# Layer 0 aggregation phase: narrower value rows in fewer PSUM banks, with the one-hot and weight-copy work shared among the vector, scalar and GpSimd engines

A Trainium2 kernel in raw Bass, reviewed for correctness before it was run.

## The reference

~~~python
import numpy as np
import jax
import jax.numpy as jnp
def _softmax(x, axis=-1):
    return jax.nn.softmax(x, axis=axis)
def _gelu(x):
    return jax.nn.gelu(x, approximate=True)
def _silu(x):
    return jax.nn.silu(x)
def _sigmoid(x):
    return jax.nn.sigmoid(x)
def _layernorm(x, axis=-1, eps=1e-05):
    m = jnp.mean(x, axis=axis, keepdims=True)
    v = jnp.var(x, axis=axis, keepdims=True)
    return (x - m) / jnp.sqrt(v + eps)
def _scatter_add(tgt, idx, src, axis=0):
    return tgt.at[idx].add(src)
def _segment_sum(src, seg, n):
    return jax.ops.segment_sum(src, seg, n)
kernel_name = 'mk_gnn_preln_d2_gnn_r64_c96231'
def setup_inputs(seed: int=0):
    np.random.seed(seed)
    _w = jnp.asarray
    def _rec_inputs():
        import jax
        import jax.numpy as jnp
        _gk = jax.random.key(seed)
        x = -0.0003713 + 1 * jax.random.normal(jax.random.fold_in(_gk, 1), (3125, 64), jnp.float32)
        _s = jax.random.randint(jax.random.fold_in(_gk, 2), (25000,), 0, 3125, jnp.int32)
        _d = jax.random.randint(jax.random.fold_in(_gk, 3), (25000,), 0, 3125, jnp.int32)
        _loop = jnp.arange(3125, dtype=jnp.int32)
        src = jnp.concatenate([_s, _d, _loop])
        dst = jnp.concatenate([_d, _s, _loop])
        _o = jnp.argsort(dst, stable=True)
        src = src[_o]
        dst = dst[_o]
        edge_attr_8 = 0.000196303 + 1.00016 * jax.random.normal(jax.random.fold_in(_gk, 11), (53125, 8), jnp.float32)
        return (x, src, dst, edge_attr_8)
    x, src, dst, edge_attr_8 = _rec_inputs()
    def _L0_gnn_setup():
        import jax, jax.numpy as jnp
        import numpy as np
        E = 3125
        M = 50000
        IN_DIM = 64
        EMBED = 64
        H = 8
        D = EMBED // H
        def _segment_softmax(logits, index, num_segments):
            seg_max = jax.ops.segment_max(logits, index, num_segments=num_segments)
            seg_max = jnp.where(jnp.isfinite(seg_max), seg_max, 0.0)
            ex = jnp.exp(logits - seg_max[index])
            seg_sum = jax.ops.segment_sum(ex, index, num_segments=num_segments)
            return ex / (seg_sum[index] + 1e-16)
        key = jax.random.key(seed)
        ks = jax.random.split(key, 12)
        s = 1.0 / np.sqrt(IN_DIM)
        inp = {'edge_features': jax.random.normal(ks[0], (E, IN_DIM), dtype=jnp.float32), 'e2e': jax.random.randint(ks[1], (2, M), 0, E, dtype=jnp.int32), 'attn_bias': jax.random.normal(ks[2], (M, H), dtype=jnp.float32), 'Wq': jax.random.uniform(ks[3], (IN_DIM, EMBED), jnp.float32, -s, s), 'bq': jax.random.uniform(ks[4], (EMBED,), jnp.float32, -s, s), 'Wk': jax.random.uniform(ks[5], (IN_DIM, EMBED), jnp.float32, -s, s), 'bk': jax.random.uniform(ks[6], (EMBED,), jnp.float32, -s, s), 'Wv': jax.random.uniform(ks[7], (IN_DIM, EMBED), jnp.float32, -s, s), 'bv': jax.random.uniform(ks[8], (EMBED,), jnp.float32, -s, s), 'Wo': jax.random.uniform(ks[9], (EMBED, EMBED), jnp.float32, -s, s), 'bo': jax.random.uniform(ks[10], (EMBED,), jnp.float32, -s, s)}
        return inp
    _L0_gnn_all = _L0_gnn_setup()
    _L0_gnn_in = {k: v for k, v in _L0_gnn_all.items() if k in ('Wq', 'bq', 'Wk', 'bk', 'Wv', 'bv', 'Wo', 'bo')}
    del _L0_gnn_all
    def _L1_gnn_setup():
        import jax, jax.numpy as jnp
        import numpy as np
        N_NODES = 25000
        N_EDGES = 6250
        D_IN = 64
        D_MODEL = 128
        D_OUT = 64
        N_HEADS = 4
        N_LAYERS = 2
        def _layer_norm(x, scale, bias, eps=1e-06):
            mu = jnp.mean(x, axis=-1, keepdims=True)
            var = jnp.var(x, axis=-1, keepdims=True)
            return (x - mu) * jax.lax.rsqrt(var + eps) * scale + bias
        def _gt_layer(embeds, edge_index, qT, kT, vT, ln_scale, ln_bias):
            rows, cols = (edge_index[0], edge_index[1])
            nvar = embeds.shape[0]
            hd = D_MODEL // N_HEADS
            row_e = embeds[rows]
            col_e = embeds[cols]
            q = (row_e @ qT).reshape(-1, N_HEADS, hd)
            k = (col_e @ kT).reshape(-1, N_HEADS, hd)
            v = (col_e @ vT).reshape(-1, N_HEADS, hd)
            att = jnp.clip(jnp.einsum('ehd,ehd->eh', q, k), -10.0, 10.0)
            exp_att = jnp.exp(att)
            att_norm = jax.ops.segment_sum(exp_att, rows, num_segments=nvar)[rows]
            att = exp_att / (att_norm + 1e-08)
            res = (att[..., None] * v).reshape(-1, D_MODEL)
            agg = jax.ops.segment_sum(res, rows, num_segments=nvar)
            out = agg + embeds
            return _layer_norm(out, ln_scale, ln_bias)
        key = jax.random.key(seed)
        ks = jax.random.split(key, 12)
        glorot = jax.nn.initializers.glorot_uniform()
        inp = {'graph_node': jax.random.normal(ks[0], (N_NODES, D_IN), dtype=jnp.float32), 'edge_index': jax.random.randint(ks[1], (2, N_EDGES), 0, N_NODES, dtype=jnp.int64) if jax.config.jax_enable_x64 else jax.random.randint(ks[1], (2, N_EDGES), 0, N_NODES, dtype=jnp.int32), 'W_P_w': glorot(ks[2], (D_IN, D_MODEL), jnp.float32), 'W_P_b': jnp.zeros((D_MODEL,), jnp.float32), 'W_pos': jax.random.uniform(ks[3], (1, D_MODEL), jnp.float32, -0.02, 0.02), 'qT': glorot(ks[4], (N_LAYERS, D_MODEL, D_MODEL), jnp.float32), 'kT': glorot(ks[5], (N_LAYERS, D_MODEL, D_MODEL), jnp.float32), 'vT': glorot(ks[6], (N_LAYERS, D_MODEL, D_MODEL), jnp.float32), 'ln_scale': jnp.ones((N_LAYERS, D_MODEL), jnp.float32), 'ln_bias': jnp.zeros((N_LAYERS, D_MODEL), jnp.float32), 'inv_w': glorot(ks[7], (D_MODEL, D_OUT), jnp.float32), 'inv_b': jnp.zeros((D_OUT,), jnp.float32)}
        return inp
    _L1_gnn_all = _L1_gnn_setup()
    _L1_gnn_in = {k: v for k, v in _L1_gnn_all.items() if k in ('W_P_w', 'W_P_b', 'W_pos', 'qT', 'kT', 'vT', 'ln_scale', 'ln_bias', 'inv_w', 'inv_b')}
    del _L1_gnn_all
    return {'x': x, 'src': src, 'dst': dst, 'edge_attr_8': edge_attr_8, 'L0_gnn_Wq': _L0_gnn_in['Wq'], 'L0_gnn_bq': _L0_gnn_in['bq'], 'L0_gnn_Wk': _L0_gnn_in['Wk'], 'L0_gnn_bk': _L0_gnn_in['bk'], 'L0_gnn_Wv': _L0_gnn_in['Wv'], 'L0_gnn_bv': _L0_gnn_in['bv'], 'L0_gnn_Wo': _L0_gnn_in['Wo'], 'L0_gnn_bo': _L0_gnn_in['bo'], 'L1_gnn_W_P_w': _L1_gnn_in['W_P_w'], 'L1_gnn_W_P_b': _L1_gnn_in['W_P_b'], 'L1_gnn_W_pos': _L1_gnn_in['W_pos'], 'L1_gnn_qT': _L1_gnn_in['qT'], 'L1_gnn_kT': _L1_gnn_in['kT'], 'L1_gnn_vT': _L1_gnn_in['vT'], 'L1_gnn_ln_scale': _L1_gnn_in['ln_scale'], 'L1_gnn_ln_bias': _L1_gnn_in['ln_bias'], 'L1_gnn_inv_w': _L1_gnn_in['inv_w'], 'L1_gnn_inv_b': _L1_gnn_in['inv_b']}
def reference(x, src, dst, edge_attr_8, L0_gnn_Wq, L0_gnn_bq, L0_gnn_Wk, L0_gnn_bk, L0_gnn_Wv, L0_gnn_bv, L0_gnn_Wo, L0_gnn_bo, L1_gnn_W_P_w, L1_gnn_W_P_b, L1_gnn_W_pos, L1_gnn_qT, L1_gnn_kT, L1_gnn_vT, L1_gnn_ln_scale, L1_gnn_ln_bias, L1_gnn_inv_w, L1_gnn_inv_b):
    import jax
    import jax.numpy as jnp
    def _L0_gnn_ref(edge_features, e2e, attn_bias, Wq, bq, Wk, bk, Wv, bv, Wo, bo):
        import jax, jax.numpy as jnp
        import numpy as np
        E = 3125
        M = 50000
        IN_DIM = 64
        EMBED = 64
        H = 8
        D = EMBED // H
        def _segment_softmax(logits, index, num_segments):
            seg_max = jax.ops.segment_max(logits, index, num_segments=num_segments)
            seg_max = jnp.where(jnp.isfinite(seg_max), seg_max, 0.0)
            ex = jnp.exp(logits - seg_max[index])
            seg_sum = jax.ops.segment_sum(ex, index, num_segments=num_segments)
            return ex / (seg_sum[index] + 1e-16)
        src_e, dst_e = (e2e[0], e2e[1])
        scale = D ** (-0.5)
        q = (edge_features @ Wq + bq).reshape(E, H, D)
        k = (edge_features @ Wk + bk).reshape(E, H, D)
        v = (edge_features @ Wv + bv).reshape(E, H, D)
        q_dst = q[dst_e]
        k_src = k[src_e]
        logits = jnp.sum(q_dst * k_src, axis=-1) * scale
        logits = logits + attn_bias
        attn = _segment_softmax(logits, dst_e, E)
        msg = v[src_e] * attn[..., None]
        out = jax.ops.segment_sum(msg, dst_e, num_segments=E)
        out = out.reshape(E, EMBED)
        return out @ Wo + bo
    def _L1_gnn_ref(graph_node, edge_index, W_P_w, W_P_b, W_pos, qT, kT, vT, ln_scale, ln_bias, inv_w, inv_b):
        import jax, jax.numpy as jnp
        import numpy as np
        N_NODES = 25000
        N_EDGES = 6250
        D_IN = 64
        D_MODEL = 128
        D_OUT = 64
        N_HEADS = 4
        N_LAYERS = 2
        def _layer_norm(x, scale, bias, eps=1e-06):
            mu = jnp.mean(x, axis=-1, keepdims=True)
            var = jnp.var(x, axis=-1, keepdims=True)
            return (x - mu) * jax.lax.rsqrt(var + eps) * scale + bias
        def _gt_layer(embeds, edge_index, qT, kT, vT, ln_scale, ln_bias):
            rows, cols = (edge_index[0], edge_index[1])
            nvar = embeds.shape[0]
            hd = D_MODEL // N_HEADS
            row_e = embeds[rows]
            col_e = embeds[cols]
            q = (row_e @ qT).reshape(-1, N_HEADS, hd)
            k = (col_e @ kT).reshape(-1, N_HEADS, hd)
            v = (col_e @ vT).reshape(-1, N_HEADS, hd)
            att = jnp.clip(jnp.einsum('ehd,ehd->eh', q, k), -10.0, 10.0)
            exp_att = jnp.exp(att)
            att_norm = jax.ops.segment_sum(exp_att, rows, num_segments=nvar)[rows]
            att = exp_att / (att_norm + 1e-08)
            res = (att[..., None] * v).reshape(-1, D_MODEL)
            agg = jax.ops.segment_sum(res, rows, num_segments=nvar)
            out = agg + embeds
            return _layer_norm(out, ln_scale, ln_bias)
        embeds = graph_node @ W_P_w + W_P_b + W_pos
        for l in range(N_LAYERS):
            embeds = _gt_layer(embeds, edge_index, qT[l], kT[l], vT[l], ln_scale[l], ln_bias[l])
        return embeds @ inv_w + inv_b
    edge_index = jnp.stack([src, dst])
    h = jnp.maximum(_layernorm(x, axis=-1), 0.0)
    x = x + _L0_gnn_ref(h, edge_index, edge_attr_8, L0_gnn_Wq, L0_gnn_bq, L0_gnn_Wk, L0_gnn_bk, L0_gnn_Wv, L0_gnn_bv, L0_gnn_Wo, L0_gnn_bo)
    h = jnp.maximum(_layernorm(x, axis=-1), 0.0)
    x = x + _L1_gnn_ref(h, edge_index, L1_gnn_W_P_w, L1_gnn_W_P_b, L1_gnn_W_pos, L1_gnn_qT, L1_gnn_kT, L1_gnn_vT, L1_gnn_ln_scale, L1_gnn_ln_bias, L1_gnn_inv_w, L1_gnn_inv_b)
    return x
_drawn_inputs = setup_inputs
def setup_inputs(seed=0):
    import zlib
    import numpy as np
    out = dict(_drawn_inputs(seed))
    spreads = {'L1_gnn_W_P_b': (0.0, 0.1),
     'L1_gnn_ln_scale': (1.0, 0.2),
     'L1_gnn_ln_bias': (0.0, 0.1),
     'L1_gnn_inv_b': (0.0, 0.1)}
    factors = {'L0_gnn_Wq': 6.327,
     'L0_gnn_bq': 8.0,
     'L0_gnn_Wk': 5.882,
     'L0_gnn_bk': 8.0,
     'L1_gnn_W_pos': 3.035}
    for name, (base, spread) in spreads.items():
        noise = np.random.default_rng([zlib.crc32(name.encode()), seed]).standard_normal(out[name].shape)
        drawn = base * np.exp(spread * noise) if base else spread * noise
        out[name] = jnp.asarray(drawn.astype(out[name].dtype))
    for name, factor in factors.items():
        out[name] = (out[name] * factor).astype(out[name].dtype)
    return out
~~~

## The kernel before

This version passed the check below.

Parts that the change does not touch are left out, as marked.

~~~python
import itertools
from contextlib import ExitStack
import concourse.bass as bass
from concourse import mybir
P = 128
N = 3125
E = 53125
D0, H0 = 64, 8
DM, H1 = 128, 4
LAYERS = 2
NB = -(-N // P)
NPAD = NB * P
TG = 4
SLOTS = 4
RING = 10
LEAD = 4
HI = 32
W0P = 2 + H0
VW0 = 96
PB = 512 // VW0
NP = -(-NB // PB)
BIG = 1.0e38
CB = 4
EC = -(-E // P)
TAIL = E - (EC - 1) * P
EG = 4
NEG = EC // EG
QUAD = 4
SIZES = [1, 1, 2, 2, 3] + [QUAD] * 23 + [2, 1]
ENDS = list(itertools.accumulate(SIZES))
NQ = len(SIZES)
T = 440
NG = T // TG
BC = 8
FAR = -1000
WHOLE = 1.5 * 2 ** 23
CLAMPED = "the vector engine clamps the block numbers to the last block"
PC = EC // 4
STEPS = 3
CG = EC // EG
INV = 2
FREE = 68
HEAD = 8
AHEAD = 4
LATE = 72
LOW = 2048
C = -(-NB // CB)
OWN = [(c, range(c * CB, min(c * CB + CB, NB))) for c in range(C)]
FIRST = [OWN[C - 1]] + OWN[:C - 1]
assert (2 + AHEAD) * EG * P // 2 <= (NP - 1) * T
assert NB % CB == 1 and N % P and ENDS[-1] == NEG and NPAD - N < P
assert T * P + P > E + NB * (P - 1) and T % BC == 0 and BC % TG == 0
assert EC % 4 == 0 and PC % EG == 0 and T * (LOW - 1) < 1 << 24 and NPAD * P < LOW * LOW and T <= 512
def turned_groups(g):
    per, first = 4 * (2 * NB + 1) // STEPS // 4, 4 * NG // 4
    at = lambda n: min(CG, max(0, (n - per) * CG // (first - per - 3)))
    return range(at(g), at(g + 1))
assert turned_groups(NG - 4).stop == CG and 4 <= INV * EG // 2
assert all(m // (PC // EG) < (g + 1) * STEPS // (2 * NB + 1) for g in range(NG) for m in turned_groups(g))
def build(nc, x, src, dst, edge_attr, wq, bq, wk, bk, wv, bv, wo, bo, wp, wpb, wpos, qT, kT, vT,
          ln_scale, ln_bias, inv_w, inv_b, out):
    f32, i32, f16, bf16 = mybir.dt.float32, mybir.dt.int32, mybir.dt.float16, mybir.dt.bfloat16
    ALU = mybir.AluOpType
    ACT = mybir.ActivationFunctionType
    AX = mybir.AxisListType
    ds = bass.ds
    ctx = ExitStack()
    with ctx:
        def sb(name, shape, dt=f32):
            return ctx.enter_context(nc.sbuf_tensor(name, shape, dt))
        def dram(name, shape, dt=f32):
            return nc.dram_tensor(name, shape, dt, kind="Internal").ap()
        def sem(name):
            return ctx.enter_context(nc.semaphore(name))
        def sems(name, n):
            return [sem(f"{name}{k}") for k in range(n)]
        sorted_d = dram("sorted_d", [P * T, W0P])
        segT0_d = dram("segT0_d", [T, P], bf16)
        segT1_d = dram("segT1_d", [T, P], bf16)
# ... lines 80 to 83 left out
        ones_below = sb("ones_below", [P, 2 * P])
        ones, below = ones_below[:, 0:P], ones_below[:, P:2 * P]
        above = sb("above", [P, P])
        after = sb("after", [P, P])
        iota = sb("iota", [P, P])
        iota16 = sb("iota16", [P, P], f16)
        ones16 = sb("ones16", [P, P], f16)
        node = sb("node", [P, 1])
        S0 = sb("S0", [P, T, W0P])
        rows0 = sb("rows0", [P, EC], i32)
        gate0 = sb("gate0", [P, T + 1])
        blk_bc = gate0[:, 0:T]
        seg0 = sb("seg0", [P, T])
        tiles = sb("tiles", [P, T], i32)
        blk0, off0, blk1 = tiles[0:1, :], tiles[32:33, :], tiles[64:65, :]
# ... lines 99 to 121 left out
                    ap = ap.rearrange("p (a b c) -> p a b c", a=shape[0], b=shape[1])
                return ap
            return take
        take = taker(arena, 18944)
        src1, dst1 = take(EC, dt=i32), take(EC, dt=i32)
        digit_i = take(EC, dt=i32)
        khi, klo = take(EC, dt=f16), take(EC, dt=f16)
        keyc = take(EC)
        A16 = take(2, EG, HI, dt=f16)
        B16 = take(2, EG, P, dt=f16)
        AT = take(2, EG, P)[0:HI]
        diag = take(2 * EG, P, dt=f16)
        zeros16 = take(P, dt=f16)
        Hs = take(2, P + 3)[0:HI]
        more = take(2 * QUAD * EG * 3).rearrange("p (q c k) -> p q c k", q=2, k=3)
        scr, scr2 = take(2, 2, 2 * P), take(2, 2, P)
        rank, first = take(QUAD, EG), take(QUAD, EG)
        place, ratio, lane = (take(QUAD * EG) for _ in range(3))
        cnt, incl, seed = take(P)[0:HI], take(P)[0:HI], take(P)[0:HI]
        look = take(4)[0:HI]
        tiles_i = take(2, dt=i32)[0:HI, 0:1]
        tiles_f, ends0 = (take(1)[0:HI] for _ in range(2))
        ge0_all = take(T)
        ge0, klo_f = ge0_all[0:HI], ge0_all[:, 0:EC]
        step0_all = take(NP - 1, T)
        step0 = step0_all[32:33]
        near_low = step0_all.rearrange("p a b -> p (a b)")[:, 0:(2 + AHEAD) * EG * P // 2].bitcast(f16).rearrange(
            "p (b j e) -> p b j e", b=2 + AHEAD, j=EG)
        near16, low16 = near_low[:, 0:2, :, :], near_low[:, 2:2 + AHEAD, :, :]
        high16 = take(AHEAD, EG, HI, dt=f16)
        attr = work[:, P:P + EC * H0].rearrange("p (a b) -> p a b", a=EC)
        kvst = attr.rearrange("p a b -> p (a b)")[:, 0:NB * 2 * D0].rearrange("p (a b) -> p a b", a=NB)
        take = taker(arena, 0)
        hs_early, sq_early = take(NB, D0), take(NB, D0)
        take = taker(arena, FREE * TG * D0)
        blk_f = take(EC, dt=f16)
        tot1, cnt1, end1, base1, ge1 = take(NB), take(NB), take(NB), take(NB), take(T)[0:NB]
        cnt1_i = take(NB, dt=i32)
        sel1, endp1 = take(NB)[0:NB], take(2)[0:NB, 0:1]
        word_i = take(EC, dt=i32)
        A1 = take(NB, EC, dt=f16)
        M1 = take(NB, PC)
        place1 = take(EC, dt=i32)
        place_f = take(EC)
        ones1 = take(PC)
        digit1 = take(PC, dt=i32)
        values = arena[:, 0:T * D0].rearrange("p (t c) -> p t c", c=D0)
        segT = arena[:, T * D0:T * D0 + 256].bitcast(bf16).rearrange("p (a e) -> p a e", a=4)[0:T // 4]
        take = taker(arena, 0)
# ... lines 171 to 176 left out
        hs, sq = take(NB, D0), take(NB, D0)
        more_kv = [take(TG, 2 * DM) for _ in range(RING - SLOTS)]
        diff = work[:, 0:P]
        take = taker(work, 0)
        RT = take(2, TG * P)
# ... lines 182 to 186 left out
        take = taker(work, 2 * TG * P + 4 * BC * P // 2 + 2 * TG * DM)
        vw0 = take(2, TG, VW0)
        take = taker(work, 2 * TG * P + 4 * BC * P // 2 + 2 * TG * DM)
        lanes = take(2 * INV, EG, P, dt=f16)
# ... lines 191 to 203 left out
        eps = sb("eps", [P, 1])
        kv = sb("kv", [P, SLOTS, TG, 2 * DM])
        ring = [kv[:, n, :, :] for n in range(SLOTS)] + more_kv
        kv_flat = kv[:, :, :, :].rearrange("p a b c -> p (a b c)")
        hT = kv_flat[0:D0 + 2, 0:NPAD]
        near = SLOTS * TG * 2 * D0
        kv_near = kv_flat[:, 0:near].rearrange("p (a b c) -> p a b c", a=SLOTS, b=TG)
        take = taker(kv_flat, near)
        stairs = take(INV, EG, T, dt=f16)
# ... lines 213 to 215 left out
        R = sb("R", [P, SLOTS, TG, P])
# ... lines 217 to 223 left out
        CH = NB * H0 // 2
# ... lines 225 to 230 left out
        PS = ctx.enter_context(nc.psum_tensor("PS", [P, 8 * 512], f32))
# ... lines 232 to 286 left out
        s_ts = sem("s_ts")
        s_pj = sem("s_pj")
        s_pjs = sem("s_pjs")
        s_tab0 = sem("s_tab0")
        s_t0 = sem("s_t0")
        s_t0s = sem("s_t0s")
        s_t0d = sem("s_t0d")
        s_gate = sem("s_gate")
        s_RT0 = sem("s_RT0")
        s_qe0 = sem("s_qe0")
        s_prod0 = sem("s_prod0")
        s_red0 = sem("s_red0")
        s_lg0 = sem("s_lg0")
        s_vc = sem("s_vc")
        s_ends_l = sem("s_ends_l")
        s_line = sem("s_line")
        s_lines = sem("s_lines")
        s_link = sem("s_link")
        s_carry = sem("s_carry")
        s_carries = sem("s_carries")
        s_shift = sem("s_shift")
        s_ex = sem("s_ex")
        s_clear0 = sem("s_clear0")
        s_R0 = sem("s_R0")
        s_vw0 = sem("s_vw0")
        s_wb = sem("s_wb")
        s_sum0 = sem("s_sum0")
        s_o = sem("s_o")
        s_rows = sem("s_rows")
        s_xb = sem("s_xb")
        s_out = sem("s_out")
        s_S1 = sem("s_S1")
        s_seg1 = sem("s_seg1")
        s_t1 = sem("s_t1")
        s_t1s = sem("s_t1s")
        s_t1d = sem("s_t1d")
        s_eT = sem("s_eT")
        s_eTs = sem("s_eTs")
        s_en = sem("s_en")
        s_emb = sem("s_emb")
        s_pq = sem("s_pq")
        s_qkv = sem("s_qkv")
        s_tab1 = sem("s_tab1")
        s_clear = sem("s_clear")
        s_dist1 = sem("s_dist1")
        s_R1 = sem("s_R1")
        s_RT1 = sem("s_RT1")
        s_qe1 = sem("s_qe1")
        s_prod1 = sem("s_prod1")
# ... lines 336 to 346 left out
        s_add = sem("s_add")
        s_kv0 = sems("s_kv0_", SLOTS)
        s_kv1 = sems("s_kv1_", RING)
        s_segb0 = sems("s_segb0_", 4)
# ... lines 351 to 363 left out
        H = banks[0][0:HI, 0:P]
        KEYS = [banks[2 + n][:, 0:2 * P] for n in range(2)]
        LOOK = [banks[4 + n][:, 0:2 * (P + 3)].rearrange("p (j e) -> p j e", j=2) for n in range(2)]
        ATP = banks[6].bitcast(f16)[0:HI, 0:EG * P].rearrange("p (j e) -> p j e", j=EG)
        STARTS = banks[7][0:HI, 0:1]
        BLOCKS0 = banks[7][:, 0:T]
        SPAN = banks[7][0:1, 480:480 + HI]
        COUNTS, BEFORE = banks[7][:, 0:NB], banks[7][:, 32:32 + NB]
        BLOCKS1 = banks[7][:, 0:T]
        def loads_sync(sp):
            most = (EC - 1) * P
            sp.wait_ge(s_tail, 1)
            for to, at in ((src1, src), (dst1, dst)):
                sp.dma_start(to[:, 0:EC - 1], at[0:most].rearrange("(p t) -> p t", p=P)).then_inc(s_ends, 16)
                sp.dma_start(to[0:TAIL, EC - 1:EC], at[most:E].rearrange("(p t) -> p t", t=1)
                             ).then_inc(s_ends, 16)
            load_x(sp)
            sp.dma_start(attr[:, 0:EC - 1, :], edge_attr[0:most].rearrange("(p t) h -> p t h", p=P)
                         ).then_inc(s_attr, 16)
            sp.dma_start(attr[0:TAIL, EC - 1, :], edge_attr[most:E]).then_inc(s_attr, 16)
            load_weights(sp)
            sp.wait_ge(s_pat, 1)
            sp.dma_start(sorted_d.rearrange("(p t) w -> p t w", p=P), S0[:, :, :]).then_inc(s_fill, 16)
        def sorted_sync(sp):
            sp.wait_ge(s_sc0, 16 * EC)
            sp.wait_ge(s_tab0, 16 * C)
            rows = sorted_d.rearrange("(p t) w -> p t w", p=P)
            sp.dma_start(S0[:, 0:HEAD * TG, :], rows[:, 0:HEAD * TG, :]).then_inc(s_head, 16)
            sp.dma_start(S0[:, HEAD * TG:T, :], rows[:, HEAD * TG:T, :]).then_inc(s_S, 16)
        iota_h = iota16[:, 0:HI].unsqueeze(1).to_broadcast([P, EG, HI])
        iota_l = iota16[:, :].unsqueeze(1).to_broadcast([P, EG, P])
        def highs(to, g):
# ... lines 396 to 413 left out
        def payload_gpsimd(gp):
# ... lines 415 to 417 left out
            nc.gpsimd.tensor_scalar(S0[:, 0:EC, 0:1], dst1.unsqueeze(2), 1.0, None, ALU.add)
            nc.gpsimd.tensor_copy(S0[:, 0:EC, 1:2].bitcast(i32), src1.unsqueeze(2)).then_inc(s_pay, 1)
            nc.gpsimd.tensor_copy(S0[:, 0:EC - 1, 2:W0P], attr[:, 0:EC - 1, :])
            nc.gpsimd.tensor_copy(S0[0:TAIL, EC - 1, 2:W0P], attr[0:TAIL, EC - 1, :]).then_inc(s_paya, 1)
        def sort_vector(dve):
            for g in range(NEG):
# ... lines 424 to 478 left out
        def rows_vector(dve, q):
            n, last = SIZES[q] * EG, ENDS[q] * EG
            recip, rest, starts = (more[:, q % 2, 0:n, k] for k in range(3))
            at, share, ln = place[:, 0:n], ratio[:, 0:n], lane[:, 0:n]
            dve.wait_ge(s_first, last // 2)
            vstep(nc.vector.tensor_tensor(at, rank.rearrange("p a b -> p (a b)")[:, 0:n],
                                          first.rearrange("p a b -> p (a b)")[:, 0:n], ALU.add))
# ... lines 486 to 488 left out
            vstep(nc.vector.scalar_tensor_tensor(ln, ln, -WHOLE, rest, ALU.add, ALU.mult))
            nc.vector.tensor_tensor(rows0[:, last - n:last], ln, at, ALU.add).then_inc(s_row, 1)
            dve.wait_ge(s_row, q + 1)
        def tables0_vector(dve):
# ... lines 493 to 505 left out
        def sort_tensor(pe):
# ... lines 507 to 531 left out
            for g in range(NEG):
                b = g % 2
                if g == LATE + 1:
                    nc.tensor.matmul(SPAN, look[:, 1:2], ident[0:HI, 0:HI], start=True, stop=True)
                    pe.wait_ge(s_ge0, 1)
                    nc.tensor.matmul(BLOCKS0, ones[0:HI, :], ge0, start=True, stop=True).then_inc(s_blk0, 1)
                pe.wait_ge(s_ats, g + 1)
                for k in range(EG // 2):
# ... lines 540 to 555 left out
        def lows_scalar(act):
            act.wait_ge(s_key, 1)
            for k in range(NEG // 3):
# ... lines 559 to 565 left out
                nc.scalar.activation(near16[:, k % 2, :, :], near16[:, k % 2, :, :], ACT.Relu, scale=-1.0,
                                     bias=ones[:, 0:1]).then_inc(s_low, 1)
        def sort_scalar(act):
            act.wait_ge(s_key, 1)
# ... lines 570 to 574 left out
            def transposed(g, b):
                act.wait_ge(s_at, g + 1)
                nc.scalar.copy(AT[:, b, :, :], ATP).then_inc(s_ats, 1)
            def table(n, slot):
                act.wait_ge(s_h, n)
                nc.scalar.copy(Hs[:, slot, 0:P], H).then_inc(s_hs, 1)
            for u in range(EG // 2):
                diagonals(u)
# ... lines 583 to 595 left out
        def scatter0_gpsimd(gp, q):
            gp.wait_ge(s_row, q + 1)
            for c in range((ENDS[q] - SIZES[q]) * EG, ENDS[q] * EG):
# ... lines 599 to 602 left out
                gp.indirect_dma_start(
                    out=sorted_d, out_offset=bass.IndirectOffsetOnAxis(ap=rows0[0:n, c:c + 1], axis=0),
                    in_=S0[0:n, c, :], in_offset=None).then_inc(s_sc0, 16)
        def scatters_gpsimd(gp):
            gp.wait_ge(s_fill, 16)
# ... lines 608 to 681 left out
        STAIRS = [banks[2 + n][:, 0:T] for n in range(2)]
# ... lines 683 to 714 left out
        def group_tensor(pe):
# ... lines 716 to 718 left out
            pe.wait_ge(s_ge1, 1)
            nc.tensor.matmul(BLOCKS1, ones[0:NB, :], ge1, start=True, stop=True).then_inc(s_blk1, 1)
        s_g = sem("s_g")
        gcount = [0]
        def gstep(ins):
            gcount[0] += 1
            ins.then_inc(s_g, 1)
            nc.gpsimd.wait_ge(s_g, gcount[0])
        def constants_gpsimd(gp):
            kw = dict(allow_small_or_imprecise_dtypes=True)
            nc.gpsimd.memset(src1[:, EC - 1:EC], NPAD)
            nc.gpsimd.memset(dst1[:, EC - 1:EC], NPAD).then_inc(s_tail, 1)
            nc.gpsimd.memset(xs[:, NB - 1:NB, :], 0.0).then_inc(s_zero, 1)
            nc.gpsimd.iota(diff, [[1, P]], base=0, channel_multiplier=-1, **kw)
            nc.gpsimd.iota(iota[:, :], [[1, P]], base=0, channel_multiplier=0, **kw)
            nc.gpsimd.iota(iota16[:, :], [[1, P]], base=0, channel_multiplier=0, **kw)
            nc.gpsimd.iota(iota_t, [[1, T]], base=0, channel_multiplier=0, **kw).then_inc(s_const, 1)
            nc.gpsimd.memset(eps[:, :], 1e-6).then_inc(s_zero, 1)
            gp.wait_ge(s_key, 1)
            gstep(nc.gpsimd.memset(S0[:, :, :], 0.0))
            nc.gpsimd.memset(S0[:, :, 0:1], float(FAR)).then_inc(s_pat, 1)
        def constants_vector(dve):
            nc.vector.memset(ones, 1.0)
# ... lines 742 to 817 left out
        def project0_scalar(act):
            act.wait_ge(s_paya, 1)
            for b in range(NB):
                act.wait_ge(s_pj, b + 1)
                nc.scalar.copy(q0[:, b, :], banks[b % 4][:, 0:D0])
                nc.scalar.copy(kvst[:, b, :], banks[b % 4][:, D0:3 * D0]).then_inc(s_pjs, 1)
        def tables0_sync(sp):
            for c, own in OWN:
# ... lines 826 to 828 left out
        def gather0_gpsimd(gp):
            gp.wait_ge(s_tab0, 16 * C)
            gp.wait_ge(s_head, 16)
            for g in range(NG):
# ... lines 833 to 836 left out
                for j in range(TG):
                    t = g * TG + j
                    gp.indirect_dma_start(
                        out=kv_near[:, g % SLOTS, j, :], out_offset=None, in_=kv0_d,
                        in_offset=bass.IndirectOffsetOnAxis(ap=S0[:, t, 1:2].bitcast(i32), axis=0)
                    ).then_inc(s_kv0[g % SLOTS], 16)
        def seg0_vector(dve):
            dve.wait_ge(s_head, 16)
            dve.wait_ge(s_S, 16)
            nodes = S0[:, :, 0:1].rearrange("p t w -> p (t w)")
            nc.vector.tensor_tensor(seg0[:, :], nodes, blk_bc, ALU.subtract).then_inc(s_seg0, 1)
            dve.wait_ge(s_seg0, 1)
            vstep(nc.vector.tensor_tensor(gate0[:, 1:T], nodes[:, 1:T], nodes[:, 0:T - 1], ALU.is_equal))
# ... lines 850 to 870 left out
        def a_vector(dve):
            def one_hot_t(g):
# ... lines 873 to 876 left out
                nc.vector.tensor_scalar(RT[:, g % 2, :], segb[:, u % 4, at:at + TG * P], node[:, 0:1], None,
                                        ALU.is_equal).then_inc(s_RT0, 1)
            one_hot_t(0)
            dve.wait_ge(s_span, 1)
            load_spans()
            for g in range(NG):
                if g + 1 < NG:
                    one_hot_t(g + 1)
                dve.wait_ge(s_kv0[g % SLOTS], 16 * TG * (g // SLOTS + 1))
                dve.wait_ge(s_qe0, g + 1)
                since(dve, s_red0, g - 1)
                nc.vector.tensor_tensor(prod[:, g % 2, :, 0:D0], kv_near[:, g % SLOTS, :, 0:D0],
                                        banks[g % 2][:, 0:TG * D0].rearrange("p (j c) -> p j c", j=TG),
                                        ALU.mult).then_inc(s_prod0, 1)
# ... lines 891 to 895 left out
                dve.wait_ge(s_red0, g + 1)
                at = S0[:, g * TG:(g + 1) * TG, 2:W0P]
                nc.vector.scalar_tensor_tensor(
                    at, red[:, g % 2, :].rearrange("p (j h) -> p j h", j=TG), (D0 // H0) ** -0.5, at,
# ... lines 900 to 904 left out
                if g == NG - 3:
                    turned_vector(dve)
        def load_tensor(table, g, most):
            _, got = nc.values_load_multi_w_load_instructions(
                table[:, g * TG:(g + 1) * TG], min_val=0, max_val=most, engines=[mybir.EngineType.PE],
                skip_runtime_bounds_check_because=CLAMPED)
            return got
# ... lines 912 to 925 left out
        def a_scalar(act):
            for g in range(NG):
                act.wait_ge(s_kv0[g % SLOTS], 16 * TG * (g // SLOTS + 1))
                nc.scalar.copy(values[:, g * TG:(g + 1) * TG, :], kv_near[:, g % SLOTS, :, D0:2 * D0]).then_inc(s_vc, 1)
                for m in turned_groups(g):
                    stairs_scalar(act, m)
        LGT = S0[:, :, 2:W0P].rearrange("p t h -> p h t")
        places0 = []
        def load_spans():
            _, got = nc.values_load_multi_w_load_instructions(
                span0[0:1, 0:NB + 1], min_val=0, max_val=T, engines=[mybir.EngineType.DVE])
            places0.extend(got)
        def runs(source_f, source_b):
            for h in range(H0):
                nc.vector.tensor_tensor_scan(fwd[:, h, 1:T + 1], gate0[:, 0:T], source_f[:, h, :], -BIG, ALU.min,
                                             ALU.max)
                done = nc.vector.tensor_tensor_scan(bwd[:, h, T:0:-1], gate0[:, T:0:-1], source_b[:, h, ::-1], -BIG,
                                                    ALU.min, ALU.max)
            vstep(done)
        def max_vector(dve):
            dve.wait_ge(s_vc, NG)
            dve.wait_ge(s_gate, 1)
            dve.wait_ge(s_lg0, NG)
            for n in range(2):
                nc.vector.memset(banks[n], 0.0)
            nodes = S0[:, :, 0:1].rearrange("p t w -> p w t")
            for line in (fwd, bwd):
                nc.vector.tensor_copy(line[:, H0:H0 + 1, 1:T + 1], nodes)
                nc.vector.memset(line[:, :, 0:1], -BIG)
                nc.vector.memset(line[:, :, T + 1:T + 2], -BIG)
            runs(LGT, LGT)
            for b in range(NB):
                nc.vector.tensor_copy(chunk_f[:, :, b:b + 1], fwd[:, :, ds(places0[b + 1], 1)])
                done = nc.vector.tensor_copy(chunk_b[:, :, b:b + 1], bwd[:, :, ds(places0[b] + 1, 1)])
            done.then_inc(s_ends_l, 1)
            dve.wait_ge(s_ends_l, 1)
            vstep(nc.vector.tensor_tensor(whole, chunk_f[:, H0, :], chunk_b[:, H0, :], ALU.is_equal))
            vstep(nc.vector.tensor_scalar(whole, whole, 2 * BIG, -BIG, ALU.mult, ALU.add))
            nc.vector.tensor_copy(whole_h, whole.unsqueeze(1).to_broadcast([P, H0, NB]))
            dve.wait_ge(s_line, 1)
            vstep(nc.vector.tensor_tensor(meets, chunk_b[:, H0, :], banks[6][:, 0:NB], ALU.is_equal))
            vstep(nc.vector.tensor_scalar(meets, meets, 2 * BIG, -BIG, ALU.mult, ALU.add))
            nc.vector.tensor_copy(meets_h, meets.unsqueeze(1).to_broadcast([P, H0, NB])).then_inc(s_link, 1)
            dve.wait_ge(s_lines, 2)
            nc.vector.memset(banks[4], 0.0).then_inc(s_clear0, 1)
            last_f, first_b, one, joined = (lines[:, k, :, :] for k in range(4))
            vstep(nc.vector.tensor_tensor(link, one, joined, ALU.min))
            for k in range(2):
                done = nc.vector.tensor_tensor_scan(last_f[:, k, :], link[:, k, :], last_f[:, k, :], -BIG,
                                                    ALU.min, ALU.max)
            vstep(done)
            nc.vector.memset(link[:, :, P - 1:P], -BIG)
            vstep(nc.vector.tensor_tensor(link[:, :, 0:P - 1], one[:, :, 0:P - 1], joined[:, :, 1:P], ALU.min))
            for k in range(2):
                done = nc.vector.tensor_tensor_scan(first_b[:, k, ::-1], link[:, k, ::-1], first_b[:, k, ::-1], -BIG,
                                                    ALU.min, ALU.max)
            vstep(done)
            nc.vector.memset(carry[:, 0, :, 0:1], -BIG)
            nc.vector.memset(carry[:, 1, :, P - 1:P], -BIG)
            nc.vector.tensor_tensor(carry[:, 0, :, 1:P], joined[:, :, 1:P], last_f[:, :, 0:P - 1], ALU.min)
            nc.vector.tensor_tensor(carry[:, 1, :, 0:P - 1], joined[:, :, 1:P], first_b[:, :, 1:P],
                                    ALU.min).then_inc(s_carry, 1)
            dve.wait_ge(s_carries, 1)
            into = banks[5][:, 0:2 * NB * H0].rearrange("p (k h b) -> p k h b", k=2, h=H0)
            for b in range(NB):
                at = fwd[:, 0:H0, ds(places0[b] + 1, 1)]
                vlag(nc.vector.tensor_tensor(at, at, into[:, 0, :, b:b + 1], ALU.max))
                at = bwd[:, 0:H0, ds(places0[b + 1], 1)]
                vlag(nc.vector.tensor_tensor(at, at, into[:, 1, :, b:b + 1], ALU.max))
# ... lines 995 to 1007 left out
                        done = nc.tensor.transpose(bank[0:CH, (n * 2 + k) * P:(n * 2 + k + 1) * P],
                                                   flat[:, k * CH:(k + 1) * CH], ident[:, :])
                return done
            turn(banks[7], (chunk_f, chunk_b)).then_inc(s_turn, 1)
            pe.wait_ge(s_link, 1)
            turn(banks[4], (whole_h, meets_h)).then_inc(s_turn, 1)
            pe.wait_ge(s_carry, 1)
            for k in range(2):
                for a in range(2):
                    done = nc.tensor.transpose(banks[5][:, (k * 2 + a) * CH:(k * 2 + a + 1) * CH], carry[:, k, a, :],
                                               ident[0:CH, 0:CH])
            done.then_inc(s_carries, 1)
        def max_scalar(act):
            for n in range(2):
                act.wait_ge(s_turn, n + 1)
                nc.scalar.copy(lines[:, 2 * n:2 * n + 2, :, :],
                               banks[(7, 4)[n]][0:CH, :].rearrange("p (k a e) -> p k a e", k=2, a=2)
                               ).then_inc(s_lines, 1)
            act.wait_ge(s_shift, 1)
            at = S0[:, :, 2:W0P]
            nc.scalar.activation(at, at, ACT.Exp).then_inc(s_ex, 1)
            act.wait_ge(s_ex, 1)
        def b_vector(dve):
            dve.wait_ge(s_ex, 1)
            vstep(nc.vector.memset(vw0[:, :, :, D0 + H0:VW0], 0.0))
            for g in range(NG):
                since(dve, s_sum0, g - SLOTS + 1)
                for j in range(TG):
                    t = g * TG + j
                    done = nc.vector.tensor_scalar(R[:, g % SLOTS, j, :], iota[:, :], seg0[:, t:t + 1], None,
                                                   ALU.is_equal)
                done.then_inc(s_R0, 1)
                since(dve, s_sum0, g - 1)
                nc.vector.tensor_tensor(
                    vw0[:, g % 2, :, 0:D0].rearrange("p j (h d) -> p j h d", h=H0),
                    values[:, g * TG:(g + 1) * TG, :].rearrange("p j (h d) -> p j h d", h=H0),
                    S0[:, g * TG:(g + 1) * TG, 2:W0P].unsqueeze(3).to_broadcast([P, TG, H0, D0 // H0]),
                    ALU.mult).then_inc(s_vw0, 1)
        def b_scalar(act):
            for g in range(NG):
                since(act, s_sum0, g - 1)
                nc.scalar.copy(vw0[:, g % 2, :, D0:D0 + H0], S0[:, g * TG:(g + 1) * TG, 2:W0P]).then_inc(s_wb, 1)
        def b_tensor(pe):
            pe.wait_ge(s_clear0, 1)
            for g in range(NG):
                places = load_tensor(off0, g, NP * 512 - VW0)
                pe.wait_ge(s_R0, g + 1)
                pe.wait_ge(s_vw0, g + 1)
                pe.wait_ge(s_wb, g + 1)
                for j in range(TG):
                    done = nc.tensor.matmul(PS[:, ds(places[j], VW0)], R[:, g % SLOTS, j, :], vw0[:, g % 2, j, :],
                                            start=False, stop=True, skip_group_check=True)
                done.then_inc(s_sum0, 1)
        PARTS = [(banks[n][:, 0:(min(n * PB + PB, NB) - n * PB) * VW0].rearrange("p (b c) -> p b c", c=VW0),
                  n * PB, min(n * PB + PB, NB)) for n in range(NP)]
        def out0_vector(dve):
            dve.wait_ge(s_sum0, NG)
            for sums, lo, hi in PARTS:
                done = nc.vector.tensor_scalar(rden[:, lo:hi, :], sums[:, :, D0:D0 + H0], 1e-16, None, ALU.add)
            vstep(done)
            flat = rden[:, :, :].rearrange("p b h -> p (b h)")
            vstep(nc.vector.reciprocal(flat, flat))
            for sums, lo, hi in PARTS:
                done = nc.vector.tensor_tensor(
                    hs[:, lo:hi, :].rearrange("p b (h d) -> p b h d", h=H0),
                    sums[:, :, 0:D0].rearrange("p b (h d) -> p b h d", h=H0),
                    rden[:, lo:hi, :].unsqueeze(3).to_broadcast([P, hi - lo, H0, D0 // H0]), ALU.mult)
            done.then_inc(s_hn, 1)
            for g in range(4):
                lo, hi = g * 7, min(g * 7 + 7, NB)
                dve.wait_ge(s_o, g + 1)
                vstep(nc.vector.tensor_tensor(
                    xs[:, lo:hi, :], xs[:, lo:hi, :],
                    banks[g][:, 0:(hi - lo) * D0].rearrange("p (b c) -> p b c", c=D0), ALU.add))
        def ones_gpsimd(gp):
            gp.wait_ge(s_shift, 1)
            nc.gpsimd.memset(hT[D0:D0 + 2, :], 1.0).then_inc(s_rows, 1)
        def out_tensor(pe):
            pe.wait_ge(s_rows, 1)
            for g in range(4):
                for b in range(g * 7, min(g * 7 + 7, NB)):
# ... lines 1089 to 1136 left out
        def project1_scalar(act, l, c, own):
            for b in own:
                n = l * NB + b
                act.wait_ge(s_pq, n + 1)
                nc.scalar.copy(qkv[:, b, :], banks[6 + n % 2][:, 0:3 * DM]).then_inc(s_qkv, 1)
        def embed_scalar(act):
            for c, own in OWN:
                w = len(own) * P
                act.wait_ge(s_eT, c + 1)
                if c >= 2:
                    act.wait_ge(s_pq, OWN[c - 2][1][-1] + 1)
                nc.scalar.copy(embT[:, c % 2, 0:w], banks[c % 2][:, 0:w]).then_inc(s_eTs, 1)
                project1_scalar(act, 0, c, own)
        def embed_vector(dve):
# ... lines 1151 to 1155 left out
        NUM = PS[:, 0:NB * DM].rearrange("p (b c) -> p b c", c=DM)
        rden1 = rden[:, :, :].rearrange("p b h -> p (b h)")[:, 0:NB * H1]
        rden1_h = rden1.rearrange("p (b h) -> p b h", h=H1)
        DEN = PS[:, NB * DM:NB * (DM + H1)]
# ... lines 1160 to 1178 left out
        def c_vector(dve, l):
            def one_hot_t(g):
# ... lines 1181 to 1186 left out
                nc.vector.tensor_scalar(RT[:, g % 2, :], segb[:, (n // (BC // TG)) % 4, at:at + TG * P],
                                        node[:, 0:1], None, ALU.is_equal).then_inc(s_RT1, 1)
            def logits(g):
                n = l * NG + g
# ... lines 1191 to 1224 left out
        def c_scalar(act, l):
            def one_hot(g):
# ... lines 1227 to 1235 left out
                nc.scalar.activation(R[:, s, :, :], R[:, s, :, :], ACT.Relu, scale=-1.0,
                                     bias=ones[:, 0:1]).then_inc(s_R1, 1)
            if l == 0:
                act.wait_ge(s_seg1, 1)
# ... lines 1240 to 1330 left out
        def post_scalar(act, l):
            def std(i, c, own):
                lo, hi = own[0], own[-1] + 1
                act.wait_ge(s_var1, l * C + i + 1)
                nc.scalar.activation(var[:, lo:hi], moments[:, lo:hi, 1], ACT.Sqrt,
                                     bias=eps[:, 0:1]).then_inc(s_std1, 1)
            def features(i, c, own):
                w = len(own) * P
# ... lines 1339 to 1345 left out
                nc.scalar.activation(embT[:, i % 2, 0:w], banks[c][:, 0:w], ACT.Identity,
                                     bias=lnb[:, l:l + 1], scale=lns[:, l:l + 1]).then_inc(s_eTs, 1)
                if i + 2 < C:
                    std(i + 2, *FIRST[i + 2])
                if l < LAYERS - 1:
                    before = sum(len(FIRST[m][1]) for m in range(i))
                    for m, b in enumerate(own):
                        n = (l + 1) * NB + before + m
                        act.wait_ge(s_pq, n + 1)
                        nc.scalar.copy(qkv[:, b, :], banks[6 + n % 2][:, 0:3 * DM]).then_inc(s_qkv, 1)
            for i in range(2):
                std(i, *FIRST[i])
# ... lines 1358 to 1391 left out
        def _(sp):
# ... lines 1393 to 1395 left out
            seg0_sync(sp)
            spread0_sync(sp)
            tables1_sync(sp, 0)
            seg1_sync(sp)
            spread1_sync(sp, 0, range(T // BC))
            spread1_sync(sp, 1, range(4))
            tables1_sync(sp, 1)
            spread1_sync(sp, 1, range(4, T // BC))
            for i, (c, own) in enumerate(FIRST):
                sp.wait_ge(s_add, i + 1)
                lo, hi = own[0] * P, min((own[-1] + 1) * P, N)
                if hi % P:
                    sp.dma_start(out[lo:hi], xs[0:hi - lo, own[0], :]).then_inc(s_out, 16)
                else:
                    sp.dma_start(out[lo:hi].rearrange("(b p) c -> p b c", p=P),
                                 xs[:, own[0]:own[-1] + 1, :]).then_inc(s_out, 16)
            sp.wait_ge(s_out, 16 * C)
        @block.gpsimd
        def _(gp):
            constants_gpsimd(gp)
            payload_gpsimd(gp)
            scatters_gpsimd(gp)
            gather0_gpsimd(gp)
            ones_gpsimd(gp)
            for l in range(LAYERS):
                gather1_gpsimd(gp, l)
        @block.vector
        def _(dve):
            constants_vector(dve)
            keys_vector(dve)
            sort_vector(dve)
            dve.wait_ge(s_x, 32)
            norm_vector(dve, 0, hs_early, sq_early)
            group_vector(dve)
            seg0_vector(dve)
            a_vector(dve)
            max_vector(dve)
            b_vector(dve)
            out0_vector(dve)
            norm_vector(dve, 1, hs, sq)
            dve.wait_ge(s_w, wcount[0])
            nc.vector.tensor_tensor(xs[:, :, :], xs[:, :, :], invb[:, :].unsqueeze(1).to_broadcast([P, NB, D0]),
                                    ALU.add).then_inc(s_xb, 1)
            embed_vector(dve)
            seg1_vector(dve)
            for l in range(LAYERS):
                clear_vector(dve, l)
                c_vector(dve, l)
                dve.wait_ge(s_xb, 1)
# ... lines 1445 to 1463 left out
        def _(pe):
# ... lines 1465 to 1470 left out
            group_tensor(pe)
            seg_tensor(pe, seg0, s_seg0, s_t0)
            a_tensor(pe)
            max_tensor(pe)
# ... lines 1475 to 1484 left out
_INS = ['x', 'src', 'dst', 'edge_attr_8', 'L0_gnn_Wq', 'L0_gnn_bq', 'L0_gnn_Wk', 'L0_gnn_bk', 'L0_gnn_Wv',
# ... lines 1486 to 1488 left out
def kernel(**inputs):
# ... lines 1490 to 1495 left out
    for name in _INS:
        a = _np.ascontiguousarray(inputs[name])
        arrays[f"in_{name}_dram"] = a
        args.append(nc.dram_tensor(f"in_{name}_dram", a.shape, _mybir.dt.from_np(a.dtype), kind="ExternalInput").ap())
    args.append(nc.dram_tensor("out_0_dram", (N, D0), _mybir.dt.from_np(_np.dtype("float32")),
# ... lines 1501 to 1505 left out
~~~

## The change

The change packs each block's layer 0 sums into 72 PSUM columns instead of 96. Seven blocks then fit in a bank, and four banks hold all 25 blocks without zero padding. The vector engine builds three of the four one-hot matrices of a group in one broadcast comparison. The scalar engine builds the fourth as relu(1 - |seg - iota|), and GpSimd takes over the copy of the softmax weights, so the aggregation loop is spread over three engines.

~~~diff
--- before.py
+++ after.py
@@ -15,9 +15,9 @@
 RING = 10
 LEAD = 4
 HI = 32
 W0P = 2 + H0
-VW0 = 96
+VW0 = D0 + H0
 PB = 512 // VW0
 NP = -(-NB // PB)
 BIG = 1.0e38
 CB = 4
@@ -46,9 +46,9 @@
 LOW = 2048
 C = -(-NB // CB)
 OWN = [(c, range(c * CB, min(c * CB + CB, NB))) for c in range(C)]
 FIRST = [OWN[C - 1]] + OWN[:C - 1]
-assert (2 + AHEAD) * EG * P // 2 <= (NP - 1) * T
+assert (2 + AHEAD) * EG * P // 2 <= 4 * T and NP <= 4
 assert NB % CB == 1 and N % P and ENDS[-1] == NEG and NPAD - N < P
 assert T * P + P > E + NB * (P - 1) and T % BC == 0 and BC % TG == 0
 assert EC % 4 == 0 and PC % EG == 0 and T * (LOW - 1) < 1 << 24 and NPAD * P < LOW * LOW and T <= 512
 def turned_groups(g):
@@ -142,9 +142,9 @@
         tiles_i = take(2, dt=i32)[0:HI, 0:1]
         tiles_f, ends0 = (take(1)[0:HI] for _ in range(2))
         ge0_all = take(T)
         ge0, klo_f = ge0_all[0:HI], ge0_all[:, 0:EC]
-        step0_all = take(NP - 1, T)
+        step0_all = take(4, T)
         step0 = step0_all[32:33]
         near_low = step0_all.rearrange("p a b -> p (a b)")[:, 0:(2 + AHEAD) * EG * P // 2].bitcast(f16).rearrange(
             "p (b j e) -> p b j e", b=2 + AHEAD, j=EG)
         near16, low16 = near_low[:, 0:2, :, :], near_low[:, 2:2 + AHEAD, :, :]
@@ -307,8 +307,10 @@
         s_shift = sem("s_shift")
         s_ex = sem("s_ex")
         s_clear0 = sem("s_clear0")
         s_R0 = sem("s_R0")
+        s_dist0 = sem("s_dist0")
+        s_Rl0 = sem("s_Rl0")
         s_vw0 = sem("s_vw0")
         s_wb = sem("s_wb")
         s_sum0 = sem("s_sum0")
         s_o = sem("s_o")
@@ -946,9 +948,10 @@
             dve.wait_ge(s_vc, NG)
             dve.wait_ge(s_gate, 1)
             dve.wait_ge(s_lg0, NG)
             for n in range(2):
-                nc.vector.memset(banks[n], 0.0)
+                done = nc.vector.memset(banks[n], 0.0)
+            done.then_inc(s_clear0, 1)
             nodes = S0[:, :, 0:1].rearrange("p t w -> p w t")
             for line in (fwd, bwd):
                 nc.vector.tensor_copy(line[:, H0:H0 + 1, 1:T + 1], nodes)
                 nc.vector.memset(line[:, :, 0:1], -BIG)
@@ -966,9 +969,8 @@
             vstep(nc.vector.tensor_tensor(meets, chunk_b[:, H0, :], banks[6][:, 0:NB], ALU.is_equal))
             vstep(nc.vector.tensor_scalar(meets, meets, 2 * BIG, -BIG, ALU.mult, ALU.add))
             nc.vector.tensor_copy(meets_h, meets.unsqueeze(1).to_broadcast([P, H0, NB])).then_inc(s_link, 1)
             dve.wait_ge(s_lines, 2)
-            nc.vector.memset(banks[4], 0.0).then_inc(s_clear0, 1)
             last_f, first_b, one, joined = (lines[:, k, :, :] for k in range(4))
             vstep(nc.vector.tensor_tensor(link, one, joined, ALU.min))
             for k in range(2):
                 done = nc.vector.tensor_tensor_scan(last_f[:, k, :], link[:, k, :], last_f[:, k, :], -BIG,
@@ -1028,31 +1030,42 @@
             nc.scalar.activation(at, at, ACT.Exp).then_inc(s_ex, 1)
             act.wait_ge(s_ex, 1)
         def b_vector(dve):
             dve.wait_ge(s_ex, 1)
-            vstep(nc.vector.memset(vw0[:, :, :, D0 + H0:VW0], 0.0))
+            most = TG - 1
             for g in range(NG):
                 since(dve, s_sum0, g - SLOTS + 1)
-                for j in range(TG):
-                    t = g * TG + j
-                    done = nc.vector.tensor_scalar(R[:, g % SLOTS, j, :], iota[:, :], seg0[:, t:t + 1], None,
-                                                   ALU.is_equal)
-                done.then_inc(s_R0, 1)
+                nc.vector.tensor_tensor(R[:, g % SLOTS, 0:most, :], iota[:, :].unsqueeze(1).to_broadcast([P, most, P]),
+                                        seg0[:, g * TG:g * TG + most].unsqueeze(2).to_broadcast([P, most, P]),
+                                        ALU.is_equal).then_inc(s_R0, 1)
                 since(dve, s_sum0, g - 1)
                 nc.vector.tensor_tensor(
                     vw0[:, g % 2, :, 0:D0].rearrange("p j (h d) -> p j h d", h=H0),
                     values[:, g * TG:(g + 1) * TG, :].rearrange("p j (h d) -> p j h d", h=H0),
                     S0[:, g * TG:(g + 1) * TG, 2:W0P].unsqueeze(3).to_broadcast([P, TG, H0, D0 // H0]),
                     ALU.mult).then_inc(s_vw0, 1)
         def b_scalar(act):
             for g in range(NG):
-                since(act, s_sum0, g - 1)
-                nc.scalar.copy(vw0[:, g % 2, :, D0:D0 + H0], S0[:, g * TG:(g + 1) * TG, 2:W0P]).then_inc(s_wb, 1)
+                t = (g + 1) * TG - 1
+                last = R[:, g % SLOTS, TG - 1, :]
+                since(act, s_sum0, g - SLOTS + 1)
+                nc.scalar.activation(last, iota[:, :], ACT.Abs, scale=-1.0, bias=seg0[:, t:t + 1]).then_inc(s_dist0, 1)
+                act.wait_ge(s_dist0, g + 1)
+                nc.scalar.activation(last, last, ACT.Relu, scale=-1.0, bias=ones[:, 0:1]).then_inc(s_Rl0, 1)
+        def b_gpsimd(gp):
+            gp.wait_ge(s_rows, 1)
+            gp.wait_ge(s_ex, 1)
+            for g in range(NG):
+                since(gp, s_wb, g)
+                since(gp, s_sum0, g - 1)
+                nc.gpsimd.tensor_copy(vw0[:, g % 2, :, D0:D0 + H0],
+                                      S0[:, g * TG:(g + 1) * TG, 2:W0P]).then_inc(s_wb, 1)
         def b_tensor(pe):
             pe.wait_ge(s_clear0, 1)
             for g in range(NG):
                 places = load_tensor(off0, g, NP * 512 - VW0)
                 pe.wait_ge(s_R0, g + 1)
+                pe.wait_ge(s_Rl0, g + 1)
                 pe.wait_ge(s_vw0, g + 1)
                 pe.wait_ge(s_wb, g + 1)
                 for j in range(TG):
                     done = nc.tensor.matmul(PS[:, ds(places[j], VW0)], R[:, g % SLOTS, j, :], vw0[:, g % 2, j, :],
@@ -1416,8 +1429,9 @@
             payload_gpsimd(gp)
             scatters_gpsimd(gp)
             gather0_gpsimd(gp)
             ones_gpsimd(gp)
+            b_gpsimd(gp)
             for l in range(LAYERS):
                 gather1_gpsimd(gp, l)
         @block.vector
         def _(dve):
~~~

## The check

The check is the build for the chip, then a run in the instruction-level simulator with its race detector on. The run must end, and the outputs must be finite and agree with the reference within bounds. The ways it can end:

A. it passes
B. a data race: two accesses to the same memory (SBUF, PSUM or DRAM) that nothing orders, a PSUM bank conflict among them
C. a semaphore race: a wait that different increments can meet, or an increment or clear that is not ordered with a wait and can change what the wait sees
D. deadlock or hang: instructions wait on each other for ever, whether the build finds the cycle, the simulator stops, or the run times out
E. NaN or inf turns up in an output or on the way
F. wrong values: finite, but they differ from the reference by more than the check allows
G. a read of memory that was never written or still holds another tile's data, or an access out of bounds
H. the build refuses the kernel: no space, an operand or instruction that the hardware rules do not allow, or a check of the builder such as low-precision accumulation
I. the chip stops the program with an error

## The review, before the run

**PSUM layout.** `VW0 = D0 + H0` is 72, so `PB` = 512 // 72 = 7 and `NP` = ceil(25 / 7) = 4. A bank holds 7 × 72 = 504 columns, so no 72-column output crosses a bank. Block 24 starts at 3·512 + 3·72 = 1752, below the load bound `NP * 512 - VW0` = 1976. `PARTS` follows the constants with 7, 7, 7 and 4 blocks.

**Zero seeds.** The matmuls use `start=False`. The Trainium skill's PSUM page says a zero seed is right whether the written bits are set or clear, so each accumulator bank needs a memset. Banks 0 and 1 are cleared in `max_vector`. Bank 4 is no longer an accumulator, so dropping its memset is correct. Banks 2 and 3 were accumulators before and are not cleared in visible code. That clear must be in an omitted line, probably after the `STAIRS` work, and the old kernel depended on it too.

**`s_clear0`.** It still has exactly one increment, now on the bank 1 memset. PE also waits for `s_R0` and `s_vw0`, which the vector engine raises after the whole max phase. The earlier signal therefore releases nothing early.

**R.** The vector engine writes `R[:, g % SLOTS, 0:most, :]` and the scalar engine writes `R[:, g % SLOTS, TG - 1, :]`, which are disjoint.
- Both wait `since(..., s_sum0, g - SLOTS + 1)`, which is group g − 4 finished for a slot reused every 4 groups.
- PE waits for `s_R0` and `s_Rl0` at g + 1.
- The scalar engine's Abs to Relu step on the same bytes is closed by `act.wait_ge(s_dist0, g + 1)`.
- Its first write follows `s_shift` and `s_ex`, hence the vector engine's max phase. Scratch aliased onto R would be finished by then.

**vw0.** The vector engine writes columns 0:64 and GpSimd writes 64:72. Both wait for `s_sum0` ≥ g − 1, which is right for two buffers. PE waits for `s_vw0` and `s_wb`. No pad columns remain, so every column that the matmul reads is written. The region is shared with `lanes`. GpSimd enters only after `s_ex`, which follows the vector engine through `s_shift` and so the turned groups.

**S0.** GpSimd reads the exponentials after `gp.wait_ge(s_ex, 1)`. Later work behind `s_sum0` is also behind its reads, because PE waits for `s_wb`.

**Deadlock.** Producers wait only for older groups, and PE waits for the current one. `b_gpsimd` follows `ones_gpsimd`, so `s_rows` is raised before anyone needs it. `gather1_gpsimd` depends on layer 1 tables, which come after this phase. All new counters run to `NG` = 110 with one producer each.

**Operands and numerics.** The broadcast comparison has shape [128, 3, 128] for both inputs and the output. `scale=-1.0` with bias `seg0` gives seg − iota, in exact small integers. Relu(1 − distance) is then exactly 1 or 0, including for the FAR padding. GpSimd touches only SBUF.

**SBUF.** `step0_all = take(4, T)` keeps its old size, so the arena does not move. `near_low` needs 1536 columns and has 1760.

**Least trusted place.** The omitted code that forms `off0` from `step0` deserves the least trust. `step0` still has four rows but only `NP - 1` = 3 steps are now meaningful. A loop over `NP - 1` is right. A reduction over all four rows would mix in stale or unwritten data. The explicit reservation of four rows suggests that the row count was separated from the step count on purpose. A hidden bank clear bounded by `NP` would be the other trap. Two more semaphores could also matter if the semaphore budget is nearly spent, but the visible declarations do not suggest so.

Chances: A 0.79, B 0.05, C 0.01, D 0.01, E 0.02, F 0.05, G 0.04, H 0.02, I 0.01.

Forecast: A

## The result

The version passed the check. It also gave the right result on a Trainium2 chip.

## An earlier try

An earlier version of this change failed with a data race:

~~~text
RaceCondition: Serialization hazard (Pool instruction with Q7 core 0 writing SBUF partitions 64-79 then Pool instruction with Q7 core 4 writing SBUF partitions 64-79): the earlier instruction is Pool instruction #876 and engine Pool is only synchronized with Pool instructions through #19 when the current instruction issues; two Q7 cores both reading, or both writing, the same 16 SBUF partitions at the same time can corrupt data and hang the Pool engine (seen on trn2 hardware). Make the Pool engine wait for the earlier instruction's completion before it issues the current one.
Earlier instruction:
I-3518 :  PL Memset wait:S[s_shift]>=1 out=[dt.float32@kv_set+262144:[[4096, 2], [1, 3200]]] mode=Const constant=1065353216  update:S[s_rows]++1
Current instruction:
I-3520 :  PL TensorCopy wait:S[s_ex]>=1 out=[dt.float32@work_set+4160:[[5632, 128], [72, 4], [1, 8]]] in=[dt.float32@S0_set+2:[[4400, 128], [10, 4], [1, 8]]]  update:S[s_wb]++1
~~~

From that version to this one:

~~~diff
--- before.py
+++ after.py
@@ -1046,20 +1046,22 @@
         def b_scalar(act):
             for g in range(NG):
                 t = (g + 1) * TG - 1
                 last = R[:, g % SLOTS, TG - 1, :]
                 since(act, s_sum0, g - SLOTS + 1)
                 nc.scalar.activation(last, iota[:, :], ACT.Abs, scale=-1.0, bias=seg0[:, t:t + 1]).then_inc(s_dist0, 1)
                 act.wait_ge(s_dist0, g + 1)
                 nc.scalar.activation(last, last, ACT.Relu, scale=-1.0, bias=ones[:, 0:1]).then_inc(s_Rl0, 1)
         def b_gpsimd(gp):
+            gp.wait_ge(s_rows, 1)
             gp.wait_ge(s_ex, 1)
             for g in range(NG):
+                since(gp, s_wb, g)
                 since(gp, s_sum0, g - 1)
                 nc.gpsimd.tensor_copy(vw0[:, g % 2, :, D0:D0 + H0],
                                       S0[:, g * TG:(g + 1) * TG, 2:W0P]).then_inc(s_wb, 1)
         def b_tensor(pe):
             pe.wait_ge(s_clear0, 1)
             for g in range(NG):
                 places = load_tensor(off0, g, NP * 512 - VW0)
                 pe.wait_ge(s_R0, g + 1)
                 pe.wait_ge(s_Rl0, g + 1)
~~~

## Which parts matter

Each of these was run through the same check:

- the change without its part at lines 970 to 970 (from `nc.vector.memset(banks[4], 0.0).then_inc(s_clear0, 1)`) of the kernel before: passed the check

## Why

The version passes, and the earlier try shows which place was most delicate: the order of GpSimd instructions among themselves. In that try, `ones_gpsimd` wrote `hT[D0:D0 + 2, :]` and the first weight copy followed with only `gp.wait_ge(s_ex, 1)` between them. The two write different bytes, one in `kv` and one in `work`, but both write in the partition block 64-79.

The tool message puts the memset on Q7 core 0 and the copy on Q7 core 4 for those partitions. The memset starts at partition 64 and the copy at partition 0. The Trainium skill's "GPSIMD Engine Reference" page says consecutive Pool instructions are no barrier between the cores.

The `s_ex` wait does not cover the memset. The memset waits for `s_shift`, and so does the scalar engine before it raises `s_ex`. Both are released by the same signal, and neither waits for the other.

The reported copy has offset 4160, which is the `vw0` base of 1024 + 2048 + 1024 = 4096 plus `D0`, so it lies in the even half. It carries the `s_ex` wait that stands once before the loop, so it is trip 0. For that pair the closing line is `gp.wait_ge(s_rows, 1)`, since the memset itself raises `s_rows`.

The second added line, `since(gp, s_wb, g)`, orders each copy behind the earlier copies. Whether it is needed on its own was not run. Reuse of one half of `vw0` is already ordered: copy g waits for `s_sum0` at g − 1, and PE raises that only after its own `s_wb` wait.

Other places hold as follows.

- **Bank geometry.** 7 × 72 = 504 columns fit in a 512-column bank, and block 24 ends at 1752 + 72 = 1824. Eight blocks would need 576 columns and cross a bank.
- **Bank 4.** It is no longer an accumulator. The run that kept `nc.vector.memset(banks[4], 0.0).then_inc(s_clear0, 1)` also passed, so deleting it saves work and repairs nothing. In that run `s_clear0` rises twice while PE waits for 1, and that did no harm.
- **Early `s_clear0`.** It now rises at the start of `max_vector`, but `pe.wait_ge(s_R0, g + 1)` still holds PE until the vector engine has reached `b_vector`.
- **R.** The vector engine fills three matrices and the scalar engine the fourth. `pe.wait_ge(s_Rl0, g + 1)` joins the second producer; without it PE could read the fourth matrix early (not run). `act.wait_ge(s_dist0, g + 1)` orders Abs before Relu on the same bytes; dropping it was not run.
- **Arena.** `near_low` needs 1536 columns. `take(4, T)` gives 1760, while leaving `take(NP - 1, T)` with the new `NP` would give 1320 (not run).
- **vw0.** No pad columns remain, and each of the 72 columns has a writer that PE waits for.

The evidence does not settle how banks 2 and 3 come to a clean start, or how the offsets are formed from `step0`, because those lines are left out. The pass shows that the whole ran clean under the race detector and gave right values, not how those lines do it.

## On a chip

This version also gave the right result on a Trainium2 chip, so the pass carried over in the run reported. One right result does not show that every timing is safe: the Trainium skill's "GPSIMD Engine Reference" page says that between consecutive Pool instructions nothing synchronises the Q7 cores except what an instruction's own implementation does, so the ordering rests on the waits in the code and not on a lucky run.

## The review in hindsight

The forecast was right. The steps that carried it were the writers and reuse waits listed for `R` and `vw0`, and the check that PE waits for each of those writers. The version without the bank 4 memset and the run that kept it both passed, which agrees with "Bank 4 is no longer an accumulator".

There is one real flaw. The review met `s_rows` only under deadlock: "`b_gpsimd` follows `ones_gpsimd`, so `s_rows` is raised before anyone needs it." It never asked why GpSimd waits for a semaphore that its own preceding instruction raises, nor why `since(gp, s_wb, g)` is there.

Those two lines are what separates this version from the try that raced. The code showed the pair before any run: a two-partition memset starting at partition 64, then a 128-partition copy on the same engine, with `s_ex` saying nothing about the memset. That the pair puts two different cores on one partition block comes from the tool message. The review's least trusted place was the offsets from `step0`, so the most delicate spot was passed without being closed.

## What to carry to other kernels

When work moves onto GpSimd, check its order against every earlier GpSimd instruction that GpSimd itself has not yet waited for, not only against other engines. Two Pool instructions that start at different partitions can put different Q7 cores on the same 16 partitions, and when both read or both write them the checker refuses that without a wait or an explicit drain, even when the bytes differ. A semaphore released by the same event as the earlier instruction does not show that instruction is finished; wait for the semaphore it raises itself.
